# A change to a kernel

A Trainium2 kernel in raw Bass. Each change is traced through the code before it is run; then its result is given, and at the end why.

## The inputs

From the reference program:

~~~python
kernel_name = 'mk_decoder_postln_d4_seqx_r8_060aa7'
~~~

The reference program's inputs, by name, type and shape:

~~~text
x: float32 [32, 128, 128]
ctx_1024: float32 [32, 77, 128]
mask_SxS2_fk1: float32 [128, 77]
mask_BxSxS2_ik0: int32 [32, 128, 77]
L0_attn_Wq: float32 [128, 128]
L0_attn_Wk: float32 [128, 128]
L0_attn_Wv: float32 [128, 128]
L0_attn_Wo: float32 [128, 128]
L0_xattn_Wq1: float32 [8, 128, 16]
L0_xattn_Wk1: float32 [8, 128, 16]
L0_xattn_Wv1: float32 [8, 128, 16]
L0_xattn_Wo1: float32 [128, 128]
L0_xattn_Wq2: float32 [8, 128, 16]
L0_xattn_Wk2: float32 [8, 128, 16]
L0_xattn_Wv2: float32 [8, 128, 16]
L0_xattn_Wo2: float32 [128, 128]
L0_xattn_E1: float32 [64, 128]
L0_xattn_D1: float32 [128, 64]
L0_xattn_E2: float32 [64, 128]
L0_xattn_D2: float32 [128, 64]
L0_xattn_g1: float32 [128]
L0_xattn_b1: float32 [128]
L0_xattn_g2: float32 [128]
L0_xattn_b2: float32 [128]
L0_xattn_g3: float32 [128]
L0_xattn_b3: float32 [128]
L0_ffn_Wr: float32 [128, 32]
L0_ffn_br: float32 [32]
L0_ffn_Wg_s: float32 [128, 64]
L0_ffn_bg_s: float32 [64]
L0_ffn_Wu_s: float32 [128, 64]
L0_ffn_bu_s: float32 [64]
L0_ffn_Wd_s: float32 [64, 128]
L0_ffn_bd_s: float32 [128]
L0_ffn_Wg: float32 [32, 128, 64]
L0_ffn_bg: float32 [32, 64]
L0_ffn_Wu: float32 [32, 128, 64]
L0_ffn_bu: float32 [32, 64]
L0_ffn_Wd: float32 [32, 64, 128]
L0_ffn_bd: float32 [32, 128]
L1_attn_w_q: float32 [16, 128, 64]
L1_attn_w_k: float32 [16, 128, 64]
L1_attn_w_v: float32 [16, 128, 64]
L1_attn_w_o: float32 [1024, 128]
L1_xattn_Wq: float32 [128, 128]
L1_xattn_bq: float32 [128]
L1_xattn_Wk: float32 [128, 128]
L1_xattn_bk: float32 [128]
L1_xattn_Wv: float32 [128, 128]
L1_xattn_bv: float32 [128]
L1_xattn_Wo: float32 [128, 128]
L1_xattn_bo: float32 [128]
L1_ffn_w1_w: float32 [512, 128]
L1_ffn_w1_s: float32 [512]
L1_ffn_w2_w: float32 [512, 128]
L1_ffn_w2_s: float32 [512]
L1_ffn_h1_w: float32 [512, 512]
L1_ffn_h1_s: float32 [512]
L1_ffn_h2_w: float32 [512, 512]
L1_ffn_h2_s: float32 [512]
L1_ffn_w3_w: float32 [128, 512]
L1_ffn_w3_s: float32 [128]
L2_attn_Wq: float32 [128, 128]
L2_attn_bq: float32 [128]
L2_attn_Wk: float32 [128, 128]
L2_attn_bk: float32 [128]
L2_attn_Wv: float32 [128, 128]
L2_attn_bv: float32 [128]
L2_attn_Wp: float32 [128, 128]
L2_attn_bp: float32 [128]
L2_xattn_Wq: float32 [128, 128]
L2_xattn_bq: float32 [128]
L2_xattn_Wk: float32 [128, 128]
L2_xattn_bk: float32 [128]
L2_xattn_Wv: float32 [128, 128]
L2_xattn_bv: float32 [128]
L2_xattn_Wo: float32 [128, 128]
L2_xattn_bo: float32 [128]
L2_ffn_gate_W: float32 [8, 128]
L2_ffn_w1_e: float32 [8, 128, 512]
L2_ffn_w3_e: float32 [8, 128, 512]
L2_ffn_w2_e: float32 [8, 512, 128]
L2_ffn_w1_s: float32 [8, 128, 64]
L2_ffn_w3_s: float32 [8, 128, 64]
L2_ffn_w2_s: float32 [8, 64, 128]
L3_attn_Wq: float32 [128, 128]
L3_attn_bq: float32 [128]
L3_attn_Wk: float32 [128, 128]
L3_attn_bk: float32 [128]
L3_attn_Wv: float32 [128, 128]
L3_attn_bv: float32 [128]
L3_attn_Wo: float32 [128, 128]
L3_attn_bo: float32 [128]
L3_attn_rel_emb: float32 [511, 8]
L3_xattn_Wq: float32 [128, 128]
L3_xattn_Wk: float32 [128, 128]
L3_xattn_Wv: float32 [128, 128]
L3_xattn_Wo: float32 [128, 128]
L3_ffn_integration_weight: float32 [128]
L3_ffn_mu: float32 [128]
L3_ffn_router_w1: float32 [128, 32]
L3_ffn_router_b1: float32 [32]
L3_ffn_router_w2: float32 [32, 8]
L3_ffn_router_b2: float32 [8]
L3_ffn_halt_w1: float32 [128, 32]
L3_ffn_halt_b1: float32 [32]
L3_ffn_halt_w2: float32 [32, 1]
L3_ffn_halt_b2: float32 [1]
L3_ffn_expert_w1: float32 [8, 256, 64]
L3_ffn_expert_b1: float32 [8, 64]
L3_ffn_expert_w2: float32 [8, 64, 384]
L3_ffn_expert_b2: float32 [8, 384]
L3_ffn_shared_w1: float32 [256, 64]
L3_ffn_shared_b1: float32 [64]
L3_ffn_shared_w2: float32 [64, 384]
L3_ffn_shared_b2: float32 [384]
L3_ffn_shared_weight: float32 []
L3_ffn_refine_w1: float32 [128, 256]
L3_ffn_refine_b1: float32 [256]
L3_ffn_refine_w2: float32 [256, 128]
L3_ffn_refine_b2: float32 [128]
~~~

## The kernel

This version passes the check below. Parts that the changes do not touch are left out, as marked.

~~~python
from contextlib import ExitStack
import numpy as np
import concourse.bass as bass
from concourse import mybir
F32 = mybir.dt.float32
BF16 = mybir.dt.bfloat16
I32 = mybir.dt.int32
U32 = mybir.dt.uint32
ALU = mybir.AluOpType
ACT = mybir.ActivationFunctionType
AX = mybir.AxisListType
ENG = mybir.EngineType
# ... lines 13 to 21 left out
L0A, L0X, L0F, L1A, L1X, L1F, L2A, L2X, L2F, L3A, L3X, L3F = range(12)
LN_KEYS = [L0A, "x1", "x2", "x3", L0X, L0F, L1A, L1X, L1F, L2A, L2X, L2F, L3A, L3X, L3F]
NORMS = ([(L0A, 0), (L0A, 1), ("x1", 0), ("x1", 1), ("x2", 0), ("x3", 0), (L0X, 0), ("x2", 1), ("x3", 1), (L0X, 1)]
         + [(k, g) for k in LN_KEYS[5:] for g in G])
SUBS = [n for n in NORMS if n[0] != L0X]
TURNS = ([(k, g) for k in ("in", L0A, "x1") for g in range(NG)] + [("x2", 0), (L0X, 0), ("x2", 1), (L0X, 1)]
# ... lines 28 to 34 left out
def build(nc, dram, cols, out, steps):
    ctx = ExitStack()
    with ctx:
# ... lines 38 to 51 left out
        y_tok = [sb(f"y_tok{g}", [P, NB, P]) for g in G]
# ... lines 53 to 63 left out
        w_first = [sb(f"w_{L}", [P, cols[L]["_width"]]) for L in (L0A, L0X)]
# ... lines 65 to 68 left out
        def W(L, name, rows=P):
            o, r, c = cols[L][name]
            t = w_first[L] if L in (L0A, L0X) else (w_even if L % 2 == 0 else w_odd)
            return t[0:r, o:o + c]
# ... lines 73 to 94 left out
        res_ready = signal("residual_ready", [("x1", 0), ("x3", 0), ("x1", 1), ("x3", 1), ("x2", 0), ("x2", 1)]
# ... lines 96 to 106 left out
        def pe_turn_state(pe, key, g):
            if key == "in":
                pe.wait_ge(x_loaded.sem, 16 * NG)
            else:
                pe.wait_ge(x_ready.sem, x_ready[key, g])
            for b in range(NB):
                mm = nc.tensor.transpose(ps[:, 6 + g, b * P:(b + 1) * P], src_of(key)[g][:, b, :], ident)
            mm.then_inc(xT_psum.sem, 1)
        def src_of(key):
            return y_tok if key in ("x1", "x2") else x_tok
        def act_copy_state(act, key, g, out, **kw):
            act.wait_ge(xT_psum.sem, xT_psum[key, g])
            nc.scalar.activation(out, bank(6 + g), ACT.Identity, **kw).then_inc(xT_ready.sem, 1)
        def dve_moments(dve, key, g):
            nc.vector.drain()
            for b in range(NB):
                nc.vector.bn_stats(stats[g][:, b, :], y_tok[g][:, b, :])
# ... lines 124 to 127 left out
        def dve_normalise(dve, key, g, out):
            dve.wait_ge(rstd_ready.sem, rstd_ready[key, g])
            for b in range(NB):
                i = nc.vector.tensor_scalar(out[:, b, :], y_tok[g][:, b, :], mean_var[g][:, b, 0:1],
                                            rstd[g][:, b:b + 1], ALU.subtract, ALU.mult)
            i.then_inc(x_ready.sem, 1)
        def dve_sum(dve, key, g, residual=None, twice=False):
            dve.wait_ge(sub_ready.sem, sub_ready[key, g])
            res = x_tok[g] if residual is None else residual
            if key in ("x2", "x3", L1X, L2A, L2X, L3A):
                rk = {"x2": "x1", "x3": "x2"}.get(key, key)
                dve.wait_ge(res_ready.sem, res_ready[rk, g])
            yf = y_tok[g][:, :, :].rearrange("p b d -> p (b d)")
            rf = res[:, :, :].rearrange("p b d -> p (b d)")
            if twice:
                i = nc.vector.scalar_tensor_tensor(out=yf, in0=rf, scalar=2.0, in1=bank(6 + g),
                                                   op0=ALU.mult, op1=ALU.add)
            else:
                i = nc.vector.tensor_tensor(yf, bank(6 + g), rf, ALU.add)
            i.then_inc(sub_read.sem, 1)
            dve_moments(dve, key, g)
        def dve_norm(dve, key, g, residual=None, twice=False):
            dve_sum(dve, key, g, residual, twice)
            dve_normalise(dve, key, g, y_tok[g] if key in ("x1", "x2", "x3") else x_tok[g])
        def pool_rstd(pool, key, g):
            pool.wait_ge(y_ready.sem, y_ready[key, g])
# ... lines 154 to 157 left out
        def pool_add_bias(pool, key, before, g, row):
# ... lines 159 to 183 left out
        def pe_l0a(pe):
# ... lines 185 to 209 left out
            for g in G:
                pe_turn_state(pe, "in", g)
# ... lines 212 to 220 left out
            pe_turn_state(pe, L0A, 0)
# ... lines 222 to 229 left out
        def act_l0a(act):
            def elu_parts(j):
# ... lines 232 to 234 left out
                nc.scalar.activation(a_ex[j % 2], ps[:, 7, 0:2 * P], ACT.Relu, scale=-1.0)
# ... lines 236 to 238 left out
                nc.scalar.activation(a_ex[j % 2], a_ex[j % 2], ACT.Exp, scale=-1.0).then_inc(a_elu.sem, 1)
            for g in G:
                act_copy_state(act, "in", g, xT[g][:, :])
# ... lines 242 to 246 left out
            act_copy_state(act, L0A, 0, xT[0][:, :])
# ... lines 248 to 298 left out
        x_D = [c.take(2 * P) for _ in range(2)]
        x_V = [c.take(P) for _ in range(2)]
        x_max = [c.take(16) for _ in range(2)]
        x_A = c.take(P)
        x_QT = c.take(P)
        x_BT = [c.take(8 * P).rearrange("p (s m) -> p s m", s=8) for _ in range(2)]
        x_M = [c.take(P) for _ in range(2)]
        x_h = [c.take(T) for g in G]
        x_res = [c.take(T).rearrange("p (b d) -> p b d", b=NB) for g in G]
        x_yT = [c.take(T) for g in G]
        x_th = [c.take(T) for g in G]
        X2 = [(n, j) for n in range(2) for j in range(8)]
        x_fold = signal("x_bottlenecks_folded", [0])
        x_M_ready = signal("x_folded_copied", [0])
        x_qkv = signal("x_qkv", X2)
        x_shift = signal("x_shifted", X2)
        x_vs = signal("x_values", X2)
        x_exp = signal("x_exp", X2)
        x_sm = signal("x_softmaxed", X2)
        x_ab = signal("x_kv_and_q", X2)
        x_Am = signal("x_kv_blocks", X2)
        x_qc = signal("x_q_copied", X2)
        x_bt = signal("x_heads", X2)
        x_bm = signal("x_heads_spread", X2)
        x_pr = signal("x_projected", X2)
        x_hp = signal("x_hidden", list(G))
        x_tn = signal("x_tanh", list(G))
        x_hs = signal("x_silu", list(G))
        def x_state(n, g):
            return xT[g] if n == 0 else x_yT[g]
        def pe_l0x(pe):
            nc.tensor.matmul(ps[:, 4, 0:P], W(L0X, "E1", 64), W(L0X, "D1", 64), start=True, stop=True)
            nc.tensor.matmul(ps[:, 4, P:2 * P], W(L0X, "E2", 64), W(L0X, "D2", 64), start=True, stop=True)\
                .then_inc(x_fold.sem, 1)
            def project(n, j):
                g, b = divmod(j, NB)
                if b == 0:
                    if n == 0 and g:
                        pe_turn_state(pe, L0A, g)
                    key = L0A if n == 0 else "x1"
                    if n == 1:
                        pe_turn_state(pe, "x1", g)
                    pe.wait_ge(xT_ready.sem, xT_ready[key, g])
                if (n, j) >= (0, 2):
                    m = 8 * n + j - 2
                    pe.wait_ge(x_shift.sem, m + 1)
                    pe.wait_ge(x_vs.sem, m + 1)
                cs = slice(b * P, (b + 1) * P)
                if n == 0:
                    mm = nc.tensor.matmul(ps[:, j % 2, 0:3 * P], xT[g][:, cs], W(L0X, "qkv0"), start=True, stop=True)
                else:
                    nc.tensor.matmul(ps[:, j % 2, 0:P], x_yT[g][:, cs], W(L0X, "qkv1")[:, 0:P], start=True, stop=True)
                    if j == 0:
                        pe.wait_ge(ctx_loaded.sem, 32)
                    mm = nc.tensor.matmul(ps[0:KC, j % 2, P:3 * P], ctxT[:, j * KC:(j + 1) * KC],
                                          W(L0X, "qkv1")[:, P:3 * P], start=True, stop=True)
                mm.then_inc(x_qkv.sem, 1)
            def kv(n, j):
                pe.wait_ge(x_sm.sem, x_sm[n, j])
                pe.wait_ge(x_vs.sem, x_vs[n, j])
                if (n, j) > (0, 0):
                    pe.wait_ge(x_Am.sem, x_Am[n, j] - 1)
                    pe.wait_ge(x_qc.sem, x_qc[n, j] - 1)
                rows = P if n == 0 else KC
                nc.tensor.matmul(ps[:, 2, 0:P], x_D[j % 2][0:rows, P:2 * P], x_V[j % 2][0:rows, :],
                                 start=True, stop=True)
                nc.tensor.transpose(ps[:, 5, 0:P], x_D[j % 2][:, 0:P], ident).then_inc(x_ab.sem, 1)
            def heads(n, j):
                pe.wait_ge(x_Am.sem, x_Am[n, j])
                pe.wait_ge(x_qc.sem, x_qc[n, j])
                if (n, j) > (0, 0):
                    pe.wait_ge(x_bm.sem, x_bm[n, j] - 1)
                nc.tensor.matmul(ps[:, 3, 0:P], x_A, x_QT, start=True, stop=True).then_inc(x_bt.sem, 1)
            def out(n, j):
                g, b = divmod(j, NB)
                pe.wait_ge(x_bm.sem, x_bm[n, j])
                for s in range(8):
                    mm = nc.tensor.matmul(ps[:, 6 + g, b * P:(b + 1) * P], x_BT[j % 2][:, s, :],
                                          W(L0X, f"Wo{n}")[:, s * P:(s + 1) * P], start=(s == 0), stop=(s == 7))
                mm.then_inc(x_pr.sem, 1)
# ... lines 379 to 385 stand in the diff
                nc.tensor.matmul(bank(4 + g), x_M[0], x_yT[g], start=True, stop=True).then_inc(x_hp.sem, 1)
            def down(g):
                pe.wait_ge(x_hs.sem, x_hs[g])
                for b in range(NB):
                    mm = nc.tensor.matmul(ps[:, 6 + g, b * P:(b + 1) * P], x_h[g][:, b * P:(b + 1) * P], x_M[1],
                                          start=True, stop=True)
                mm.then_inc(sub_ready.sem, 1)
            project(*X2[0])
            for i in range(len(X2) + 2):
                if 0 <= i - 1 < len(X2):
                    heads(*X2[i - 1])
                if i + 1 < len(X2):
                    project(*X2[i + 1])
                if i < len(X2):
                    kv(*X2[i])
# ... lines 401 to 410 stand in the diff
        def act_l0x(act):
# ... lines 412 to 419 stand in the diff
                if n == 0:
                    act_copy_state(act, L0A, g, xT[g][:, :])
                else:
                    act_copy_state(act, "x1", g, x_yT[g], scale=W(L0X, "g1c"), bias=W(L0X, "b1c"))
            for i, (n, j) in enumerate(X2):
                if i + 1 < len(X2) and X2[i + 1][1] % NB == 0:
                    copy_state(X2[i + 1][0], X2[i + 1][1] // NB)
                act.wait_ge(x_shift.sem, x_shift[n, j])
                nc.scalar.activation(x_D[j % 2], x_D[j % 2], ACT.Exp, scale=0.5).then_inc(x_exp.sem, 1)
                if i >= 2:
                    act.wait_ge(x_ab.sem, i - 1)
                nc.scalar.activation(x_V[j % 2], ps[:, j % 2, 2 * P:3 * P], ACT.Copy).then_inc(x_vs.sem, 1)
                act.wait_ge(x_ab.sem, x_ab[n, j])
                if i:
# ... lines 434 to 441 stand in the diff
                dve.wait_ge(x_qkv.sem, x_qkv[n, j])
                if (n, j) >= (0, 2):
                    dve.wait_ge(x_ab.sem, x_ab[n, j] - 2)
                d = x_D[j % 2].rearrange("p (h e) -> p h e", e=16)
                s = ps[:, j % 2, 0:2 * P].rearrange("p (h e) -> p h e", e=16)
                m = x_max[j % 2]
                if n == 0:
                    early = C("early").rearrange("p (o e) -> p o e", o=1).to_broadcast([P, 8, 16])
                    nc.vector.tensor_tensor(d[:, 0:8, :], s[:, 0:8, :], early, ALU.add)
                    nc.vector.drain()
                    nc.vector.tensor_reduce(m[:, 0:8], d[:, 0:8, :], AX.X, ALU.max)
                    nc.vector.tensor_reduce(m[:, 8:16], s[:, 8:16, :], AX.X, ALU.max)
                    nc.vector.drain()
                    nc.vector.tensor_tensor(d[:, 0:8, :], d[:, 0:8, :], bcast(m[:, 0:8], 16), ALU.subtract)
                    i = nc.vector.tensor_tensor(d[:, 8:16, :], s[:, 8:16, :], bcast(m[:, 8:16], 16), ALU.subtract)
                else:
                    nc.vector.tensor_reduce(m, s, AX.X, ALU.max)
                    nc.vector.drain()
                    i = nc.vector.tensor_tensor(d, s, bcast(m, 16), ALU.subtract)
                i.then_inc(x_shift.sem, 1)
            def soft(n, j):
                dve.wait_ge(x_exp.sem, x_exp[n, j])
                d = x_D[j % 2].rearrange("p (h e) -> p h e", e=16)
                m = x_max[j % 2]
                nc.vector.tensor_reduce(m, d, AX.X, ALU.add)
                nc.vector.drain()
                nc.vector.reciprocal(m, m)
                nc.vector.drain()
                nc.vector.tensor_tensor(d, d, bcast(m, 16), ALU.mult).then_inc(x_sm.sem, 1)
            def blocks(n, j):
                dve.wait_ge(x_ab.sem, x_ab[n, j])
                if (n, j) > (0, 0):
                    dve.wait_ge(x_bt.sem, x_bt[n, j] - 1)
                nc.vector.tensor_tensor(x_A, ps[:, 2, 0:P], C("block16"), ALU.mult).then_inc(x_Am.sem, 1)
            def spread(n, j):
                dve.wait_ge(x_bt.sem, x_bt[n, j])
                if (n, j) >= (0, 2):
                    dve.wait_ge(x_pr.sem, x_pr[n, j] - 2)
                src = ps[:, 3, 0:P].rearrange("p (o m s) -> p o m s", o=1, s=8).to_broadcast([P, 8, 16, 8])
                msk = C("head16").rearrange("p (h o q) -> p h o q", o=1, q=1).to_broadcast([P, 8, 16, 8])
                dst = x_BT[j % 2].rearrange("p s (h m) -> p h m s", h=8)
                nc.vector.tensor_tensor(dst, src, msk, ALU.mult).then_inc(x_bm.sem, 1)
            def silu(g):
                dve.wait_ge(x_tn.sem, x_tn[g])
                nc.vector.scalar_tensor_tensor(out=x_h[g], in0=x_th[g], scalar=1.0, in1=bank(4 + g),
                                               op0=ALU.add, op1=ALU.mult).then_inc(x_hs.sem, 1)
            def last_sum(g):
                nc.vector.drain()
                nc.vector.tensor_tensor(y_tok[g][:, :, :], y_tok[g][:, :, :], each_sequence(W(L0X, "g3")), ALU.mult)
                nc.vector.drain()
# ... lines 492 to 516 stand in the diff
            dve_sum(dve, "x2", 1, x_res[1])
            dve_normalise(dve, L0X, 0, x_tok[0])
            dve_normalise(dve, "x2", 1, y_tok[1])
            dve_l0f_biased(dve, 0)
            silu(1)
            dve_l0f_weights(dve, 0)
            dve_norm(dve, "x3", 1, x_res[1])
            last_sum(1)
            dve_normalise(dve, L0X, 1, x_tok[1])
        def pool_l0x(pool):
            def affine(key, g, k):
                pool.wait_ge(xT_psum.sem, xT_psum[key, g])
                nc.gpsimd.tensor_tensor(x_res[g], y_tok[g][:, :, :], each_sequence(W(L0X, f"g{k}")), ALU.mult)
                nc.gpsimd.drain()
                nc.gpsimd.tensor_tensor(x_res[g], x_res[g], each_sequence(W(L0X, f"b{k}")), ALU.add)\
                    .then_inc(res_ready.sem, 1)
            for g in G:
                pool_rstd(pool, "x1", g)
                affine("x1", g, 1)
                nc.gpsimd.tensor_tensor(x_tok[g][:, :, :], x_tok[g][:, :, :], each_sequence(W(L0X, "b3")), ALU.add)\
                    .then_inc(res_ready.sem, 1)
            pool_rstd(pool, "x2", 0)
            affine("x2", 0, 2)
            pool_rstd(pool, "x3", 0)
            pool_rstd(pool, L0X, 0)
            pool_rstd(pool, "x2", 1)
            affine("x2", 1, 2)
            pool_rstd(pool, "x3", 1)
            pool_rstd(pool, L0X, 1)
        def split3(src, dst):
            nc.vector.tensor_copy(dst[:, :, 0, :], src)
            nc.vector.drain()
            nc.vector.tensor_tensor(src, src, dst[:, :, 0, :], ALU.subtract)
            nc.vector.drain()
            nc.vector.tensor_copy(dst[:, :, 1, :], src)
            nc.vector.drain()
            nc.vector.tensor_tensor(src, src, dst[:, :, 1, :], ALU.subtract)
            nc.vector.drain()
            return nc.vector.tensor_copy(dst[:, :, 2, :], src)
        def pe_turn_result(pe, key, g, copied, subT):
            pe.wait_ge(copied.sem, copied[g])
            for b in range(NB):
                mm = nc.tensor.transpose(ps[:, 6 + g, b * P:(b + 1) * P], subT[g][:, b * P:(b + 1) * P], ident)
            mm.then_inc(sub_ready.sem, 1)
        c = Carve(0)
        f_lg = [c.take(NB * 32).rearrange("p (b e) -> p b e", b=NB) for g in G]
        f_rep = [c.take(NB * 32).rearrange("p (b e) -> p b e", b=NB) for g in G]
        f_top = [c.take(NB * 8).rearrange("p (b e) -> p b e", b=NB) for g in G]
        f_sum = [c.take(NB) for g in G]
        f_w3 = [c.take(NB * 48).bitcast(BF16).rearrange("p (b s e) -> p b s e", b=NB, s=3) for g in G]
        f_wT3 = [c.take(T // 2, 96).bitcast(BF16) for g in G]
        f_wT = [c.take(T, 32) for g in G]
        f_sg = [c.take(T) for _ in range(2)]
        f_h = [c.take(T) for _ in range(2)]
        f_hw = [c.take(T) for _ in range(2)]
        f_sT = [c.take(T) for g in G]
        f_bdf = c.take(P, 96)
        f_bd3 = c.take(3 * P // 2, 96).bitcast(BF16).rearrange("p (s d) -> p s d", s=3)
        NP = 17
        FP = [(g, p) for g in G for p in range(NP)]
        f_route = signal("f_logits", list(G))
        f_bias = signal("f_logits_biased", list(G))
        f_tanh = signal("f_tanh", list(G))
        f_split = signal("f_weights_split", list(G))
        f_turn = signal("f_weights_turned", list(G))
        f_wc = signal("f_weights_copied", list(G))
        f_gu = signal("f_gate_up", FP)
        f_silu = signal("f_silu", FP)
        f_hid = signal("f_up_done", FP)
        f_wtd = signal("f_hidden_weighted", FP)
        f_down = signal("f_down", FP)
        f_copied = signal("f_result_copied", list(G))
        def pe_l0f_route(pe, g):
            if g == 0:
                pe.wait_ge(w_loaded[L0F].sem, 16)
            pe_turn_state(pe, L0X, g)
            pe.wait_ge(xT_ready.sem, xT_ready[L0X, g])
            for b in range(NB):
                mm = nc.tensor.matmul(ps[:, 4 + g, 32 * b:32 * b + 32], xT[g][:, b * P:(b + 1) * P],
                                      W(L0F, "Wr"), start=True, stop=True)
# ... lines 597 to 651 left out
        def act_affinity(act, g):
            act.wait_ge(f_bias.sem, f_bias[g])
            nc.scalar.activation(f_rep[g], f_lg[g], ACT.Tanh, scale=0.5).then_inc(f_tanh.sem, 1)
        def act_l0f_affinity(act):
            act_copy_state(act, L0X, 0, xT[0][:, :])
            act_affinity(act, 0)
        def act_l0f(act):
# ... lines 659 to 662 left out
            for i, (g, p) in enumerate(FP):
# ... lines 664 to 666 left out
                if i == 5:
                    act_copy_state(act, L0X, 1, xT[1][:, :])
# ... lines 669 to 674 left out
                nc.scalar.activation(f_sg[i % 2][0:rows, :], ps[0:rows, i % 2, :], ACT.Silu, bias=bg)\
# ... lines 676 to 679 left out
        def copy_result(act, g):
            act.wait_ge(f_acc.sem, f_acc[g])
            nc.scalar.activation(f_sT[g], bank(6 + g), ACT.Identity, bias=W(L0F, "bds")).then_inc(f_copied.sem, 1)
# ... lines 683 to 768 left out
        def pe_l1a(pe):
# ... lines 770 to 833 left out
            pe_turn_state(pe, L0F, 0)
# ... lines 835 to 837 left out
            for i in range(NU + 5):
# ... lines 839 to 844 left out
                if i == 5:
                    pe_turn_state(pe, L0F, 1)
# ... lines 847 to 858 left out
        def act_l1a(act):
# ... lines 860 to 873 left out
            act_copy_state(act, L0F, 0, xT[0][:, :])
            values(0)
            project(0)
            for i in range(NU + 5):
# ... lines 878 to 882 left out
                if i < NU:
                    act.wait_ge(b_sub.sem, b_sub[i])
                    nc.scalar.activation(b_P[i % 3], b_P[i % 3], ACT.Exp, scale=0.125).then_inc(b_exp.sem, 1)
                if i == 5:
                    act_copy_state(act, L0F, 1, xT[1][:, :])
# ... lines 888 to 1032 left out
        def act_exp(act, L, u, scale):
            act.wait_ge(c_sub.sem, c_sub[L, u])
            p = CB[L]["P"][u % 3]
            nc.scalar.activation(p, p, ACT.Exp, scale=scale).then_inc(c_exp.sem, 1)
# ... lines 1037 to 1043 left out
        def act_heads(act, L, g):
            act.wait_ge(c_pv.sem, c_pv[L, 8 * g + 7])
            kw = {} if L == L3X else {"bias": W(L, "bv")}
            nc.scalar.activation(CB[L]["oT"][g], bank(6 + g), ACT.Identity, **kw).then_inc(c_oc.sem, 1)
        def dve_less_max(dve, L, u):
# ... lines 1049 to 1056 left out
            if L in (L2X, L3X):
                j = u // 2
                neg = m["neg"][:, j if L == L3X else 0, :].rearrange("p (r k) -> p r k", r=1).to_broadcast([P, 4, KC])
                scale = float(np.float32(8.0) ** np.float32(0.5 if L == L3X else -0.5))
                for o in range(2):
                    nc.vector.scalar_tensor_tensor(out=p4[:, o, :, :], in0=s[:, o, :, :], scalar=scale, in1=neg,
# ... lines 1063 to 1091 left out
        def pe_context(L):
            m = CB[L]
            def run(pe):
# ... lines 1095 to 1103 left out
                def queries(g):
                    pe_turn_state(pe, PREV[L], g)
# ... lines 1106 to 1139 left out
        def act_context(L):
            m = CB[L]
            scale = float(1.0 / np.sqrt(np.float32(8.0))) if L == L1X else 1.0
            def run(act):
                act.wait_ge(c_mask.sem, c_mask[L])
                for g in G:
                    act.wait_ge(c_kvp.sem, c_kvp[L, g])
                    for r in range(4):
                        kw = {} if L == L3X else {"bias": m["bk"][:, r:r + 1]}
                        i = nc.scalar.activation(m["k"][g][:, :, r, :],
                                                 ps[:, g, 0:NB * KC].rearrange("p (b k) -> p b k", b=NB),
                                                 ACT.Identity, scale=C("res4")[:, r:r + 1], **kw)
# ... lines 1152 to 1154 left out
                act_copy_state(act, PREV[L], 0, xT[0][:, :])
                for i in range(16 + 2):
                    if i == 5:
                        act_copy_state(act, PREV[L], 1, xT[1][:, :])
                    if i < 16:
                        act_exp(act, L, i, scale)
# ... lines 1161 to 1231 left out
        def pe_l1f(pe):
            pe.wait_ge(w_loaded[L1F].sem, 16)
            for i, (g, c) in enumerate(GC):
                if c == 0:
                    pe_turn_state(pe, L1X, g)
# ... lines 1237 to 1265 left out
        def act_l1f(act):
            act.wait_ge(g_const.sem, 1)
            for i, (g, c) in enumerate(GC):
                if c == 0:
                    act_copy_state(act, L1X, g, xT[g][:, :])
# ... lines 1271 to 1273 left out
                nc.scalar.activation(g_th[i % 2], bank(i % 2), ACT.Tanh, scale=g_s1h[:, c:c + 1]).then_inc(g_tanh.sem, 1)
            for s, (w, dst) in enumerate((("h1", g_y), ("h2", g_h))):
                for g, c in GC:
                    act.wait_ge(g_mm.sem, g_mm[s, g, c])
                    nc.scalar.activation(dst[g][:, c, :], bank(4 + c % 2), ACT.Gelu, scale=W(L1F, w + "s")[:, c:c + 1])\
                        .then_inc(g_gelu.sem, 1)
            for g in G:
                act.wait_ge(g_acc.sem, g_acc[g])
                nc.scalar.activation(g_sT[g], bank(6 + g), ACT.Identity, scale=W(L1F, "w3s")).then_inc(g_copied.sem, 1)
# ... lines 1283 to 1316 left out
        def pe_l2a(pe):
            pe.wait_ge(w_loaded[L2A].sem, 16)
            for g in G:
                pe_turn_state(pe, L1F, g)
# ... lines 1321 to 1345 left out
        def act_l2a(act):
            for g in G:
                act_copy_state(act, L1F, g, xT[g][:, :])
# ... lines 1349 to 1431 left out
        def pe_l2f(pe):
            pe.wait_ge(w_loaded[L2F].sem, 16)
            def route(g):
                pe_turn_state(pe, L2X, g)
# ... lines 1436 to 1495 left out
        def act_l2f(act):
# ... lines 1497 to 1505 left out
            act_copy_state(act, L2X, 0, xT[0][:, :])
            exps(0)
            weights(0)
            for i, (g, n) in enumerate(EC):
                if i == 9:
                    act_copy_state(act, L2X, 1, xT[1][:, :])
# ... lines 1512 to 1586 left out
        def pe_l3a(pe):
            pe.wait_ge(w_loaded[L3A].sem, 16)
            for g in G:
                pe_turn_state(pe, L2F, g)
# ... lines 1591 to 1644 left out
        def act_l3a(act):
            for g in G:
                act_copy_state(act, L2F, g, xT[g][:, :])
            act.wait_ge(c_mask.sem, c_mask[L3A])
            for g in G:
                act.wait_ge(r_k.sem, r_k[g])
                for r in range(4):
                    i = nc.scalar.activation(R["k"][g][:, :, r, :], bank(4 + g).rearrange("p (b k) -> p b k", b=NB),
                                             ACT.Identity, scale=R["rs"][:, r:r + 1], bias=R["bk"][:, r:r + 1])
# ... lines 1654 to 1781 left out
        def pe_l3f(pe):
# ... lines 1783 to 1866 left out
            for g in G:
                if g == 1:
                    pe.wait_ge(i_taken.sem, i_taken["router", 0])
                pe_turn_state(pe, L3X, g)
# ... lines 1871 to 1904 left out
        def act_l3f(act):
# ... lines 1906 to 1908 left out
            def hidden(s):
                g, it = ST[s]
                for p in range(4):
                    take(("hidden", s, p), i_h[g][p], f=ACT.Gelu, bias=W(L3F, "eb1")[:, p:p + 1])
                take(("hidden", s, 4), i_sh[g][0:64, :], 64, f=ACT.Gelu, bias=W(L3F, "sb1", 64))
                take(("hidden", s, 5), i_hh[g], 32, f=ACT.Gelu, bias=W(L3F, "hb1", 32))
            def halt(s):
                take(("halt", s), i_th[ST[s][0]], f=ACT.Tanh, scale=0.5, bias=i_hb)
            def gates(s, j):
# ... lines 1918 to 1925 left out
                nc.scalar.activation(i_sp[q % 2], i_sp[q % 2], ACT.Exp, scale=-1.0)
                nc.scalar.drain()
                nc.scalar.activation(i_sp[q % 2], i_sp[q % 2], ACT.Ln, bias=1.0).then_inc(i_act.sem, 1)
                act.wait_ge(i_ctl.sem, i_ctl[q, 2])
                nc.scalar.activation(i_tg[q % 2], bank(o + 2), ACT.Tanh, scale=0.5).then_inc(i_act.sem, 1)
                if it:
                    act.wait_ge(i_ctl.sem, i_ctl[q, 0])
                    nc.scalar.activation(i_ta[q % 2], bank(o), ACT.Tanh, scale=0.5).then_inc(i_act.sem, 1)
            def refine(g):
                for k in range(2):
                    take(("refine", g, k), i_h[g][k], f=ACT.Gelu, bias=W(L3F, "fb1")[:, k:k + 1])
                take(("refine", g, 2), i_res[g], f=ACT.Identity, scale=W(L3F, "iw"), bias=i_iwb)
            act.wait_ge(w_loaded[L3F].sem, 16)
            nc.scalar.activation(i_mix[:, 0:1], W(L3F, "sw"), ACT.Tanh, scale=0.5)
            for g in G:
                act_copy_state(act, L3X, g, xT[g][:, :])
                take(("router", g), i_rh[g], 32, f=ACT.Gelu, bias=W(L3F, "rb1", 32))
# ... lines 1943 to 2118 left out
        for L, fs in ((L0X, (pe_l0x, act_l0x, dve_l0x, pool_l0x)), (L0F, (pe_l0f, act_l0f, dve_l0f, pool_l0f)),
# ... lines 2120 to 2128 left out
        with nc.Block() as block:
            @block.sync
            def _(sp):
# ... lines 2132 to 2134 left out
                for L in (L0A, L0X):
# ... lines 2136 to 2146 left out
        with nc.Fori(0, steps) as step:
            with nc.Block() as block:
                @block.sync
                def _(sp):
# ... lines 2151 to 2154 left out
                    if last > L0X:
# ... lines 2156 to 2167 left out
                    for g in G:
                        k = [L0A, L0X, L0F, L1A, L1X, L1F, L2A, L2X, L2F, L3A, L3X, L3F][last - 1]
# ... lines 2170 to 2191 left out
def arrange(inp):
# ... lines 2193 to 2247 left out
    def scale(n):
        return f[n].reshape(-1, P).T
    packs[5] = [("w1", chunks("L1_ffn_w1_w")), ("w2", chunks("L1_ffn_w2_w")), ("h1", chunks("L1_ffn_h1_w")),
                ("h2", chunks("L1_ffn_h2_w")), ("w3", chunks("L1_ffn_w3_w")),
                *[(f"{n}s", scale(f"L1_ffn_{n}_s")) for n in ("w1", "w2", "h1", "h2", "w3")]]
# ... lines 2253 to 2288 left out
    for key, items in packs.items():
# ... lines 2290 to 2296 left out
        cols[key] = where
        arrays["const" if key == "const" else f"w{key}"] = np.ascontiguousarray(np.concatenate(parts, 1))
# ... lines 2299 to 2317 left out
~~~

## The check

Each version is built for the chip and then run in the instruction-level simulator with its race detector on. The run must end, and the outputs must be finite and agree with the reference within bounds. A version can fail by a data race, a semaphore race, a deadlock, NaN or inf, wrong values, a read of memory that it has not written, or a refusal by the build. The simulator fills memory that was never written with NaN and refuses most reads of bytes that still belong to an earlier tile. The race detector takes semaphore waits and drains, with what follows from them, as order. Queue order serves between TensorE's matmuls and transposes, except in the row-tile case below; on another engine it does not order a compute instruction's write after an earlier compute instruction's read, whatever the distance. It also counts as data races, when nothing orders them, two engines on one PSUM bank and 32-partition quadrant, reads included; two matmuls from different row tiles of one tiling mode into one bank and quadrant; and two Pool instructions in which different Q7 cores both read or both write the same 16 partitions, the cores being counted from each operand's start partition. A wait on an engine's compute instruction covers its earlier compute instructions. Most reads of SBUF or PSUM bytes last written under another tensor's name are refused, padding included.

## Change 1, to the kernel above

~~~diff
--- before.py
+++ after.py
@@ -379,7 +379,6 @@
                 if b == NB - 1:
                     nc.tensor.drain().then_inc(sub_ready.sem, 1)
             def hidden(g):
-                pe_turn_state(pe, "x2", g)
                 pe.wait_ge(xT_ready.sem, xT_ready["x2", g])
                 if g == 0:
                     pe.wait_ge(x_M_ready.sem, 1)
@@ -401,10 +400,13 @@
                 if i >= 2:
                     out(*X2[i - 2])
                 if i == 14:
+                    pe_turn_state(pe, "x2", 0)
+                if i == 15:
                     hidden(0)
-                if i == 15:
+                if i == 16:
                     down(0)
             pe_l0f_route(pe, 0)
+            pe_turn_state(pe, "x2", 1)
             hidden(1)
             down(1)
             nc.tensor.drain().then_inc(layer_done.sem, 1)
@@ -412,8 +414,9 @@
             act.wait_ge(x_fold.sem, 1)
             nc.scalar.activation(x_M[0], ps[:, 4, 0:P], ACT.Copy)
             nc.scalar.activation(x_M[1], ps[:, 4, P:2 * P], ACT.Copy, scale=0.5).then_inc(x_M_ready.sem, 1)
+            def ffn_state(g):
+                act_copy_state(act, "x2", g, x_yT[g], scale=W(L0X, "g2c"), bias=W(L0X, "b2c"))
             def ffn_gate(g):
-                act_copy_state(act, "x2", g, x_yT[g], scale=W(L0X, "g2c"), bias=W(L0X, "b2c"))
                 act.wait_ge(x_hp.sem, x_hp[g])
                 nc.scalar.activation(x_th[g], bank(4 + g), ACT.Tanh, scale=0.5).then_inc(x_tn.sem, 1)
             def copy_state(n, g):
@@ -434,8 +437,10 @@
                     act.wait_ge(x_bt.sem, i)
                 nc.scalar.activation(x_QT, ps[:, 5, 0:P], ACT.Copy).then_inc(x_qc.sem, 1)
                 if i == 14:
-                    ffn_gate(0)
+                    ffn_state(0)
+            ffn_gate(0)
             act_l0f_affinity(act)
+            ffn_state(1)
             ffn_gate(1)
         def dve_l0x(dve):
             def shift(n, j):
@@ -492,25 +497,22 @@
                 dve.wait_ge(res_ready.sem, res_ready["x3", g])
                 nc.vector.tensor_tensor(y_tok[g][:, :, :], y_tok[g][:, :, :], x_tok[g][:, :, :], ALU.add)
                 dve_moments(dve, L0X, g)
+            norms = {6: ("x1", 0), 10: ("x1", 1), 14: ("x2", 0)}
             for i in range(len(X2) + 1):
                 if i < len(X2):
                     shift(*X2[i])
-                if i in (6, 10):
-                    dve_normalise(dve, "x1", (i - 6) // 4, y_tok[(i - 6) // 4])
-                if i == 14:
-                    dve_normalise(dve, "x2", 0, y_tok[0])
+                if i in norms:
+                    key, g = norms[i]
+                    dve_sum(dve, key, g, None if key == "x1" else x_res[g])
                 if i:
                     blocks(*X2[i - 1])
                 if i < len(X2):
                     soft(*X2[i])
+                if i in norms:
+                    dve_normalise(dve, *norms[i], y_tok[norms[i][1]])
                 if i:
                     spread(*X2[i - 1])
-                if i in (5, 9):
-                    dve_sum(dve, "x1", (i - 5) // 4)
-                if i == 13:
-                    dve_sum(dve, "x2", 0, x_res[0])
-                if i == 15:
-                    silu(0)
+            silu(0)
             dve_sum(dve, "x3", 0, x_res[0])
             dve_normalise(dve, "x3", 0, y_tok[0])
             last_sum(0)
~~~

### Trace

1. The hunks in order.
 - `hidden(g)` loses its `pe_turn_state(pe, "x2", g)` (bank 6+g, `x_ready`, `xT_psum`).
 - The PE loop turns x2,0 at i=14, runs `hidden(0)` at 15 and `down(0)` at 16. After the loop, `pe_turn_state(pe, "x2", 1)` stands between `pe_l0f_route(pe, 0)` and `hidden(1)`.
 - ACT splits `ffn_gate` into `ffn_state` (bank 6+g to `x_yT[g]`) and `ffn_gate` (bank 4+g to `x_th[g]`).
 - ACT runs `ffn_state(0)` at i=14, `ffn_gate(0)` after the loop, and `ffn_state(1)` after the affinity.
 - DVE moves each `dve_sum` from the end of trips 5, 9, 13 to just after `shift` in trips 6, 10, 14. Each normalise moves to after `soft`. `silu(0)` moves to after the loop.

2. Counter order. `TURNS` has, one after another, x1,0; x1,1; x2,0; L0X,0; x2,1; L0X,1. PE now turns x1,0 in project(8), x1,1 in project(12), x2,0 at i=14, L0X,0 in `pe_l0f_route`, x2,1 after that, and L0X,1 later. ACT copies in the same order: `ffn_state(0)`, the L0X,0 copy in `act_l0f_affinity`, `ffn_state(1)`. Each `xT_psum` and `xT_ready` value still names its own event.

3. Does `sub_ready` keep its order x1,0; x1,1; x2,0; x3,0; x2,1; x3,1? `out(i-2)` with b=3 falls on X2[3], X2[7], X2[11], X2[15], so on PE trips 5, 9, 13, 17. `down(0)` at trip 16 lies between 13 and 17, as x3,0 must. One trip later it would have stood behind out(15) and swapped two counts; at 16 it does not. On DVE the `NORMS` order x1,0; x1,1; x2,0; x3,0; L0X,0; x2,1 also holds.

4. DVE trip 6. `shift(6)` needs project(6), issued in PE trip 5. `dve_sum("x1", 0)` then waits for out(3), the last item of PE trip 5. Before that, PE trip 5 needs heads(4): `x_Am` and `x_qc` of item 4, from DVE trip 5 and ACT trip 4. It also needs kv(5): `x_sm` from soft(5) in DVE trip 5, and `x_vs` from ACT trip 5. out(3) needs spread(3), from DVE trip 4. Nothing there lies behind the DVE's wait. `blocks(5)` follows, on kv(5), already issued.

5. Normalise in trip 6 stands after `soft(6)`, which needs exp(6), which needs shift(6), done earlier in the trip. `rstd_ready` comes from Pool, which waits on `y_ready` of the sum. The next consumer is project(8) in PE trip 7, by `x_ready`. Before it, heads(6) needs blocks(6) in DVE trip 7, which follows shift(7), fed by project(7) in PE trip 6. ACT's x1,0 copy at trip 7 waits only for that turn. No cycle. Trip 10 repeats this with out(7) from PE trip 9 and project(12) in PE trip 11.

6. Trip 14. The sum waits for out(11) (PE 13) and `res_ready["x1", 0]`, which Pool gives after the x1,0 turn of PE trip 7. Before `pool_rstd(pool, "x2", 0)` Pool also passes `affine("x1", 1, 1)`, released by the turn in PE trip 11. PE trip 14 runs heads(13), project(15), kv(14) on soft(14), out(12) on spread(12), and then the turn on `x_ready` of x2,0. The DVE issues that normalise after soft(14) and before spread(13), and spread(13) needs only heads(13) and out(11). ACT reaches `ffn_state(0)` after its `x_QT` copy of trip 14, which needs kv(14) and heads(13), both ahead of the turn. Everything proceeds.

7. Tail. PE 15: heads(14), kv(15), out(13), `hidden(0)`. kv(15) needs ACT's `x_vs` of trip 15, behind `ffn_state(0)`, whose turn was in PE 14. PE 16: heads(15), out(14), `down(0)` on `x_hs`. `silu(0)` lies behind DVE trip 16, whose blocks(15) needs kv(15) and whose spread(15) needs heads(15), both issued before `down(0)`. `ffn_gate(0)` lies behind ACT trip 15, which needs heads(14) and kv(15). Could `down(0)` hold out(15) from something that `silu(0)` needs? spread(15) waits for `x_pr[n, j] - 2`, which is out(13), not out(15). It closes.

8. After the loop. PE, which issues out(15) in its last trip, then runs route(0), turn x2,1, `hidden(1)`. DVE runs x3,0, `last_sum(0)`, `dve_sum("x2", 1)` on out(15), normalise L0X,0, normalise x2,1, `dve_l0f_biased`. ACT does the L0X,0 copy, then the affinity on `f_bias`, then `ffn_state(1)`. The body of the bias step and the end of the route are left out, but their order among these events is that of the text before the change.

9. Bank 6. out(8..11) write it in PE 10..13; the sum at DVE 14 reads it after `sub_ready`. The turn writes only after `x_ready`, a DVE increment later than that read. ACT's copy then reads it, and `down(0)` writes after `x_hs`, which follows `xT_ready`, `hidden(0)` and the tanh. The x3,0 sum reads after `sub_ready`, and turn L0X,0 waits for a later `x_ready`. While DVE reads bank 6 in trip 14, out(12) writes bank 7, another bank; the Trainium skill on PSUM says accesses on different banks run clean.

10. Bank 7 in trip 10: the sum follows out(7). The next writer, turn x1,1, waits for the normalise, and out(12) follows that turn's ACT copy by `xT_ready` in project(12). Closed.

11. Bank 4. `hidden(0)` now stays in it through PE 16 until the tanh and `silu(0)` have read it. The next writer printed is the route's `ps[:, 4 + g, ...]` with g=0, behind `down(0)` and its `x_hs` wait. The earlier fold data is read before `x_M_ready`, which `hidden(0)` waits for. Tanh and silu, on two engines, are ordered by `x_tn`. Bank 5 takes the kv transposes; `hidden(1)` comes after heads(15), which waited for `x_qc`. No conflict.

12. SBUF reuse. `ffn_state(0)` overwrites `x_yT[0]`, last read by project(11); its `xT_psum` wait is on a later PE instruction and so covers that read. `x_res[0]` is overwritten by `affine("x2", 0, 2)` after `pool_rstd` waited for `y_ready`, after the x2,0 sum that read it. `y_tok[0]` is overwritten by that sum after `res_ready`, which covers Pool's read and, by Pool's `xT_psum` wait, the transposes'.

13. DVE neighbours, where the Trainium skill says the DRAIN between ops does not make a same-engine read-after-write safe. Sum to bn_stats: `dve_moments` begins with `nc.vector.drain()`. Moments to normalise: the wait through Pool, plus the drains of `soft`. Normalise x2,0 writes `y_tok[0]` in trip 14, and the x3 sum rewrites it after the drains of shift(15) and soft(15). `mean_var[0]`, read by the x1 normalise in trip 6, is rewritten in trip 14, with many drains between. `shift` then sum, sum then `blocks`, normalise then `spread` share no bytes. `silu(0)` then the x3 sum: `x_h`, `x_th` and bank 4 against `y_tok`, `x_res` and bank 6.

14. New names: `ffn_state` and `norms` are defined before use. `key, g` in the loop are locals of `dve_l0x`, and the helpers take their own `g`. Residuals: `None` for x1 gives `x_tok`, and `x_res[g]` for x2, as before. No operand is new.

15. Weighing: the same arithmetic in a shifted schedule, with counts in order. The riskiest point is `down(0)` at PE 16 blocking on a `silu(0)` that now sits behind the whole DVE loop. It is closed by `dve.wait_ge(x_pr.sem, x_pr[n, j] - 2)`, since out(13) is already issued. The forecast is a pass.

Verdict before the run: it passes the check (chance of passing: 92 in 100).

### Result

The version passed the check.

## Why change 1 passed

A near version deadlocked:

~~~text
DeadlockException: Deadlock detected!
simulate(): machine quiescent with 6 timeline(s) still parked — deadlock:
  Core 0: ACT waits for PE, PE waits for ACT.
  The program has branches, so an instruction said to be still to come may never run.
  Core 0: ACT is stuck at I-4779 (EventSemaphore, just before kernel.py:435): x_kv_and_q (Sem140) is 15 and must be >= 16. PE I-261 (Matmult, kernel.py:365) adds 1 on each pass of its loop, and PE is stuck in that loop at I-596; 15 more instructions would add to it.
[cut]
~~~

From that version to this one:

~~~diff
--- before.py
+++ after.py
@@ -380,5 +380,4 @@
                     nc.tensor.drain().then_inc(sub_ready.sem, 1)
             def hidden(g):
-                pe_turn_state(pe, "x2", g)
                 pe.wait_ge(xT_ready.sem, xT_ready["x2", g])
                 if g == 0:
@@ -402,8 +401,11 @@
                     out(*X2[i - 2])
                 if i == 14:
+                    pe_turn_state(pe, "x2", 0)
+                if i == 15:
                     hidden(0)
                 if i == 16:
                     down(0)
             pe_l0f_route(pe, 0)
+            pe_turn_state(pe, "x2", 1)
             hidden(1)
             down(1)
@@ -413,6 +415,7 @@
             nc.scalar.activation(x_M[0], ps[:, 4, 0:P], ACT.Copy)
             nc.scalar.activation(x_M[1], ps[:, 4, P:2 * P], ACT.Copy, scale=0.5).then_inc(x_M_ready.sem, 1)
+            def ffn_state(g):
+                act_copy_state(act, "x2", g, x_yT[g], scale=W(L0X, "g2c"), bias=W(L0X, "b2c"))
             def ffn_gate(g):
-                act_copy_state(act, "x2", g, x_yT[g], scale=W(L0X, "g2c"), bias=W(L0X, "b2c"))
                 act.wait_ge(x_hp.sem, x_hp[g])
                 nc.scalar.activation(x_th[g], bank(4 + g), ACT.Tanh, scale=0.5).then_inc(x_tn.sem, 1)
@@ -434,7 +437,9 @@
                     act.wait_ge(x_bt.sem, i)
                 nc.scalar.activation(x_QT, ps[:, 5, 0:P], ACT.Copy).then_inc(x_qc.sem, 1)
-                if i == 15:
-                    ffn_gate(0)
+                if i == 14:
+                    ffn_state(0)
+            ffn_gate(0)
             act_l0f_affinity(act)
+            ffn_state(1)
             ffn_gate(1)
         def dve_l0x(dve):
~~~

The place most easily broken is the PE–ACT exchange around x2, group 0. PE must not wait for the copied state while ACT still needs a later PE trip before copying it.

In the near version `hidden(0)` ran at PE trip 14. It made the turn and at once met `pe.wait_ge(xT_ready.sem, xT_ready["x2", g])`. The copy that raises that semaphore sat in `ffn_gate(0)` at the end of ACT trip 15, behind `act.wait_ge(x_ab.sem, x_ab[n, j])`. For item 15 that wait needs 16, and kv(15), the sixteenth increment, belongs to PE trip 15. The message shows this: `x_kv_and_q` is 15 and must be at least 16, with ACT waiting for PE and PE for ACT. The part printed does not name PE's awaited semaphore; by the code it is `xT_ready`, the only wait on ACT between kv(14) and kv(15) that ACT had not yet served.

Here PE trip 14 only issues `pe_turn_state(pe, "x2", 0)`, and `ffn_state(0)` closes ACT trip 14. Before it ACT needs kv(14) and heads(13), both ahead of the turn on PE. `hidden(0)` waits in trip 15, after kv(15). `ffn_gate(0)` follows ACT's loop, needing nothing from PE beyond `hidden(0)`, kv(15) and heads(14).

The rule comes from the code's in-order streams and the message. Whether one of the two moves alone would do is not run.

On a chip. No chip run of this version is shown, and a pass in the simulator leaves that open.

The trace in hindsight. The forecast was right. Step 6 decided it: ACT reaches `ffn_state(0)` on kv(14) and heads(13), "both ahead of the turn"; step 7 places `hidden(0)` after kv(15) and finishes the tail. Step 15 ranked `down(0)` behind `silu(0)` as riskiest, while the near run broke at the x2 copy, a place step 6 had closed. One sentence of step 9 is false, though harmless: out(12) cannot write bank 7 while DVE reads bank 6 in trip 14, since on PE it stands behind heads(13), which waits for `x_Am` of blocks(13), and blocks(13) follows that sum on DVE. The other steps hold. Step 8 rested on left-out code, the body of the bias step and the end of the route; the pass settles that doubt in the simulator.

To carry over. When a turn, its copy and the matmul that uses it move between trips of a software pipeline, list for the copying engine every wait ahead of the copy, and check that the other engine issues each of them before it blocks on that copy.
